# A change to a kernel

A Trainium2 kernel in raw Bass. Each change is traced through the code before it is run; then its result is given, and at the end why.

## The inputs

The reference program's inputs, by name, type and shape:

~~~text
x: float32 [4, 512, 128]
ctx_768: float32 [4, 77, 96]
mask_BxS2_bf1: bool [4, 77]
L0_xattn_Wq: float32 [128, 128]
L0_xattn_bq: float32 [128]
L0_xattn_Wkv: float32 [256, 96]
L0_xattn_bkv: float32 [256]
L0_xattn_Wo: float32 [128, 128]
L0_xattn_bo: float32 [128]
L0_ffn_clip_x: float32 [1]
L0_ffn_clip_down: float32 [1]
L0_ffn_w_gate: float32 [352, 128]
L0_ffn_w_up: float32 [352, 128]
L0_ffn_w_down: float32 [128, 352]
L1_xattn_Wq: float32 [128, 128]
L1_xattn_Wk: float32 [96, 128]
L1_xattn_Wv: float32 [96, 128]
L1_xattn_Wo: float32 [128, 128]
L1_ffn_gate_w: float32 [8, 128]
L1_ffn_gate_b: float32 [8]
L1_ffn_rms_w: float32 [8]
L1_ffn_w1: float32 [8, 128, 256]
L1_ffn_b1: float32 [8, 256]
L1_ffn_w2: float32 [8, 256, 128]
L1_ffn_b2: float32 [8, 128]
~~~

## The kernel

This version passes the check below. Parts that the changes do not touch are left out, as marked.

~~~python
from contextlib import ExitStack
import numpy as np
import concourse.bass as bass
from concourse import mybir
F32 = mybir.dt.float32
F32R = mybir.dt.float32r
BF16 = mybir.dt.bfloat16
U8 = mybir.dt.uint8
ALU = mybir.AluOpType
ACT = mybir.ActivationFunctionType
AX = mybir.AxisListType
B, S, D = 4, 512, 128
NT = S // 128
M, MP = 77, 78
# ... lines 15 to 24 left out
C_VMASK, C_DMASK, C_BQ = 133, 133 + 2 * HW, 133 + 2 * HW + 16
CW = C_BQ + 2
I0 = 352
IT = [128, 128, 96]
# ... lines 29 to 38 left out
ORDER = {
# ... lines 40 to 51 left out
    "DVE": (
# ... lines 53 to 56 left out
        "hround/0 hround/1 hround/2 down/0 lnx/0 hround/3 down/1 q/0 lnx/1 lnx/2 down/2 tok/0/0-1 lnx/3 tok/0/2-7 q/1 tok/0/8-15 twice/0 tok/1/0 "
        "max/0 down/3 tok/1/1-2 q/2 tok/1/3-15 twice/1 tok/2/0-1 max/1 tok/2/2-4 q/3 tok/2/5 on/0 tok/2/6-11 wo/0 tok/2/12-15 twice/2 tok/3/0 ln/0 "
        "tok/3/1 ln/1 ln/2 max/2 tok/3/2 ln/3 tok/3/3-4 x1/0 tok/3/5-6 on/1 tok/3/7 gset/0 tok/3/8-13 wo/1 tok/3/14-15 twice/3 max/3 x1/1 on/2 wo/2 "
        "experts/0 on/3 experts/1 experts/2 experts/3 wo/3 experts/4 experts/5 experts/6 experts/7 experts/8 experts/9 experts/10 experts/11 "
        "experts/12 experts/13 experts/14 experts/15",
    ),
    "PE": (
        "spin0/0 spin0/1 xt/0 spin0/2 spin0/3 q/0 spin0/4 vr0/0 vr0/1 spin0/5 tok/0/0-1 vr0/2 tok/0/2 vr0/3 xt/1 tok/0/3 spin0/6 tok/0/4 q/1 "
        "tok/0/5-6 spin0/7 tok/0/7-15 tok/1/0 max/0 tok/1/1-2 idle/0 key/0/0 xt/2 key/0/1 tok/1/3 key/0/2 tok/1/4-5 q/2 tok/1/6 key/0/3 tok/1/7 "
        "key/0/4 tok/1/8-9 key/0/5 tok/1/10 pv/0/0 key/0/6 tok/1/11-12 key/0/7 tok/1/13 key/0/8-9 tok/1/14 key/0/10 tok/1/15 pv/0/1 key/0/11 max/1 "
        "tok/2/0 pv/0/2 tok/2/1 xt/3 idle/1 tok/2/2 key/1/0 tok/2/3 q/3 key/1/1 tok/2/4 key/1/2 tok/2/5 on/0 key/1/3 tok/2/6-7 key/1/4-5 ot/0 "
        "tok/2/8-9 key/1/6 wo/0 tok/2/10-11 key/1/7-8 tok/2/12 pv/1/0 tok/2/13 key/1/9-10 tok/2/14-15 key/1/11 tok/3/0 max/2 pv/1/1-2 tok/3/1 nt/0 "
        "idle/2 key/2/0 tok/3/2-3 key/2/1 tok/3/4 on/1 tok/3/5 key/2/2-3 tok/3/6-7 key/2/4-5 ot/1 tok/3/8-9 key/2/6 tok/3/10-11 wo/1 tok/3/12-13 "
        "key/2/7-9 pv/2/0 key/2/10 tok/3/14-15 key/2/11 pv/2/1 max/3 wqt/0 pv/2/2 idle/3 nt/1 wqt/1 wqt/2 key/3/0 on/2 key/3/1-2 kt/0 key/3/3-4 ot/2 "
        "key/3/5-6 wo/2 pv/3/0 vr/0 key/3/7 vr/1 key/3/8-9 pv/3/1 key/3/10-11 nt/2 pv/3/2 vr/2 on/3 vr/3 ot/3 wo/3 nt/3",
        "idle/0 down/0 spin1/0 idle/1 dt/0 spin1/1 down/1 spin1/2 down/2 dt/1 spin1/3 spin1/4 xt/0 dt/2 spin1/5 q/0 spin1/6 spin1/7 xt/1 tok/0/0-4 "
        "q/1 tok/0/5-8 xt/2 tok/0/9 down/3 tok/0/10-12 spin1/8 tok/0/13-15 tok/1/0-1 max/0 dt/3 q/2 spin1/9 tok/1/2 key/0/0 idle/2 tok/1/3 key/0/1 "
        "tok/1/4 key/0/2 tok/1/5 key/0/3 tok/1/6 key/0/4 tok/1/7 key/0/5-6 tok/1/8 pv/0/0 key/0/7 tok/1/9 key/0/8 tok/1/10 key/0/9 tok/1/11-12 "
        "key/0/10 tok/1/13-14 key/0/11 tok/1/15 pv/0/1 tok/2/0 max/1 tok/2/1-2 pv/0/2 tok/2/3 xt/3 q/3 tok/2/4 key/1/0 tok/2/5 key/1/1 on/0 key/1/2 "
        "tok/2/6 key/1/3-4 tok/2/7 ot/0 key/1/5 tok/2/8 key/1/6 tok/2/9 wo/0 tok/2/10 key/1/7 tok/2/11 pv/1/0-1 tok/2/12 key/1/8 tok/2/13 key/1/9 "
        "tok/2/14-15 key/1/10 tok/3/0 key/1/11 max/2 tok/3/1-2 pv/1/2 tok/3/3 x1/0 tok/3/4-6 key/2/0 on/1 key/2/1-2 tok/3/7-8 key/2/3-4 ot/1 tok/3/9 "
        "key/2/5 tok/3/10 key/2/6 tok/3/11 wo/1 tok/3/12 key/2/7 tok/3/13 key/2/8 tok/3/14 pv/2/0 key/2/9-10 tok/3/15 pv/2/1 key/2/11 max/3 experts/0 "
        "pv/2/2 x1/1 idle/3 key/3/0-1 on/2 key/3/2-5 ot/2 key/3/6-7 pv/3/0 key/3/8-9 wo/2 key/3/10-11 pv/3/1-2 experts/1 experts/2 on/3 experts/3 "
        "experts/4 ot/3 wo/3 experts/5 experts/6 experts/7 experts/8 experts/9 experts/10 experts/11 experts/12 experts/13 experts/14 experts/15",
    ),
}
def build(nc, a, out):
    with ExitStack() as ctx:
# ... lines 85 to 91 left out
        xn = sb("xn", [128, B * NT, D])
        stats = sb("stats", [128, B, NT, 6])
# ... lines 94 to 99 left out
        ident = cst[:, 0:128]
# ... lines 101 to 107 left out
        wq, wo = wqo[:, 0:2, :], wqo[:, 2:4, :]
        bq = cst[:, C_BQ:C_BQ + 2]
# ... lines 110 to 122 left out
        qhi = sb("qhi", [128, 2, S], F32R)
        qlo = sb("qlo", [128, 2, S], F32R)
# ... lines 125 to 136 left out
        xt = tbuf[:, 0:2 * S].rearrange("p (n c) -> p n c", n=2)
# ... lines 138 to 140 left out
        ot = tbuf[:, 5 * S:6 * S]
        sg = tbuf[:, 2 * S:6 * S].rearrange("p (n c) -> p n c", n=4)
        hq = tbuf[:, :].bitcast(BF16).rearrange("p (b n c) -> p b n c", b=B, n=3)
        sbuf4 = sb("sbuf4", [128, 2 * S])
        dtmp = sbuf4[:, :].rearrange("p (n c) -> p n c", n=2)
# ... lines 146 to 153 left out
        wdT = sb("wdT", [128, 3, D], BF16)
# ... lines 155 to 158 left out
        sdq = sb("sdq", [D, 1])
# ... lines 160 to 182 left out
        xh1, xl1 = qhi, qlo
# ... lines 184 to 187 left out
        tok = [ps(f"ps_tok{i}") for i in range(2)]
        key = [ps(f"ps_key{i}") for i in range(2)]
        acc = [ps(f"ps_acc{i}") for i in range(2)]
        m0 = ps("ps_m0")
        m1 = ps("ps_m1")
        gate_bank, up_bank = tok + acc, key + [m0, m1]
        x_in = [sem(f"x_in{b}") for b in range(B)]
        s_names = (
            "consts_in bo_in ctx_in wkv_in wq_in wqo_in krow_in qrow_in mask_in wffn_in clip_in w1_in w2_in gate_in "
# ... lines 197 to 203 stand in the diff
            "w1_put gelu_ready h_split w2_done yt_copied yT_put y_done out_done"
        )
        q = {n: sem(n) for n in s_names.split()}
        xn_ready = [sem(f"xn_ready{b}") for b in range(B)]
# ... lines 208 to 220 left out
        def order(engine, L):
            jobs = []
            for entry in ORDER[engine][L].split():
                job, b, *parts = entry.split("/")
                lo, _, hi = (parts[0] if parts else "0").partition("-")
                jobs += [(job, int(b), part) for part in range(int(lo), int(hi or lo) + 1)]
            return jobs
        @block.sync
        def _(sp):
# ... lines 230 to 232 left out
            sp.dma_start(wqo[:, 0, :], a["wqo"][:, 0, :]).then_inc(q["wq_in"], 16)
            x_load(1)
            sp.dma_start(wqo[:, 1:4, :], a["wqo"][:, 1:4, :]).then_inc(q["wqo_in"], 16)
# ... lines 236 to 253 left out
            for L in range(2):
# ... lines 255 to 259 left out
                for job, b, part in order("SP", L):
                    u = B * L + b
                    if job == "q":
                        s = u % 3
                        sp.wait_ge(q["q_hi"], u + 1)
                        if u >= 3:
                            sp.wait_ge(q["key_put"], 12 * (u - 2))
                        for g in range(G):
                            r = slice(32 * g, 32 * g + 32)
                            move(qst[0:32, s, g, :], qhi[r, u % 2, :], stack_q[u % 2][g])
                            if b > 0:
                                move(qst[64:96, s, g, :], qhi[r, u % 2, :], stack_q[u % 2][g])
                            if g == 0:
                                sp.wait_ge(q["q_lo"], u + 1)
                            move(qst[32:64, s, g, :], qlo[r, u % 2, :], stack_q[u % 2][g])
# ... lines 275 to 280 left out
            for b in range(B):
                sp.wait_ge(q["y_done"], b + 1)
                sp.dma_start(out[b].rearrange("(p t) d -> p t d", t=NT), xn[:, NT * b:NT * b + NT, :]).then_inc(q["out_done"], 16)
            sp.wait_ge(q["out_done"], 16 * B)
        @block.gpsimd
        def _(pool):
# ... lines 287 to 291 left out
            done(nc.gpsimd.memset(mhalf[:, :], -0.5), "pool_self")
            def rstd_of(n):
# ... lines 294 to 296 left out
                if n in LN_ON_POOL:
                    pool.wait_ge(q["rstd_ready"], n + 1)
                    for t in range(NT):
                        ins = nc.gpsimd.tensor_scalar(xn[:, NT * b + t, :], x[:, NT * b + t, :], mv[:, b, t, 0:1],
                                                      rstd[:, b, t:t + 1], ALU.subtract, ALU.mult)
                    ins.then_inc(xn_ready[b], 1)
# ... lines 303 to 327 left out
            for b in range(B):
                pool.wait_ge(xn_ready[b], 1)
                for t in range(NT):
                    done(nc.gpsimd.tensor_tensor(x[:, NT * b + t, :], x[:, NT * b + t, :], bo[:, :], ALU.add), "xb_set")
# ... lines 332 to 348 left out
            for b in range(2, B):
                v = xn[:, NT * b:NT * b + NT, :]
                pool.wait_ge(q["nt_copied"], b + 1)
                done(nc.gpsimd.tensor_scalar(v, v, rqs[:, 0:1], QMAX, ALU.mult, ALU.min), "pool_self")
                done(nc.gpsimd.tensor_scalar(v, v, -QMAX - 1.0, MAGIC, ALU.max, ALU.add), "xq_pool")
            pool.wait_ge(q["w1_in"], 16)
            done(nc.gpsimd.tensor_copy(w1h[:, :], w1f[:, :]), "pool_self")
            done(nc.gpsimd.tensor_tensor(w1l[:, :], w1f[:, :], w1h[:, :].bitcast(F32), ALU.subtract), "w1_split")
# ... lines 357 to 361 left out
            done(nc.gpsimd.tensor_copy(w2h[:, :], w1f[:, :]), "pool_self")
            done(nc.gpsimd.tensor_tensor(w2l[:, :], w1f[:, :], w2h[:, :].bitcast(F32), ALU.subtract), "w2_split")
            for n in range(3 * B, 4 * B):
                rstd_of(n)
            for b in range(B):
                pool.wait_ge(q["lg_ms"], b + 1)
                done(nc.gpsimd.tensor_scalar(s4[:, 1, :], s4[:, 0, :], 1.0 / E, EPS32, ALU.mult, ALU.add), "pool_self")
# ... lines 369 to 372 left out
        def _(act):
# ... lines 374 to 377 left out
            def weights_transposed(j):
                if j == 0:
                    act.wait_ge(q["clip_in"], 16)
                    act.activation(eclip[:, :], clip[:, :], ACT.Exp, scale=-1.0).then_inc(q["csc_ready"], 1)
                act.wait_ge(q["wqT_put"], j + 1)
                src = tok[j % 2]
                if j < 2:
                    act.activation((wgT, wuT)[j][:, :], src[:, 0:I0], ACT.Identity, bias=magic[:, 0:1]).then_inc(q["wqT_copied"], 1)
                else:
                    act.activation(wdT[:, 0:2, :], src[:, 0:256].rearrange("p (t d) -> p t d", t=2), ACT.Identity, bias=magic[:, 0:1])
                    act.activation(wdT[0:IT[2], 2, :], src[0:IT[2], 256:384], ACT.Identity, bias=magic[0:IT[2], 0:1]).then_inc(q["wqT_copied"], 1)
            def keys_widened(b0, b1):
                for half, src in enumerate((khi, klo)):
                    for hh_ in range(HG):
                        ins = act.activation(kbd[:, half, b0:b1, hh_, :], src[:, b0 * MP:b1 * MP].rearrange("p (b j) -> p b j", b=b1 - b0).bitcast(F32),
                                             ACT.Copy, scale=kmask[:, hh_:hh_ + 1])
                return ins
            def attention(L):
                for job, b, j in order("ACT", L):
                    u = B * L + b
                    if job == "key":
# ... lines 399 to 401 left out
                        act.wait_ge(q["key_put"], n + 1)
                        if u >= 1:
                            act.wait_ge(q["pv_put"], 3 * (u - 1) + j // G + 1)
# ... lines 405 to 410 stand in the diff
                        act.activation(xt[:, u % 2, :], m0[:, :], ACT.Copy).then_inc(q["xt_copied"], 1)
                    if job == "copy":
                        act.wait_ge(q["pv_put"], 3 * (u + 1))
                        if u >= 1:
                            act.wait_ge(q["on_put"], u)
# ... lines 416 to 428 stand in the diff
                                act.wait_ge(q["key_put"], 12 * (u - 2))
                            for g in range(G):
                                act.dma_start(qst[64:96, u % 3, g, :].bitcast(F32), qhi[32 * g:32 * g + 32, u % 2, :].bitcast(F32)
                                              ).then_inc(stack_q[u % 2][g], 16)
                    if job == "ot":
# ... lines 434 to 440 stand in the diff
                            act.wait_ge(q["mt_split"], u)
                        act.activation(mthi[:, :], m0[0:2 * H, :], ACT.Copy).then_inc(q["mt_hi"], 1)
                    if job == "wqt":
# ... lines 444 to 452 left out
                        keys_widened(0, B).then_inc(q["k_split"], 1)
                    if job == "nt":
                        act.wait_ge(q["nt_put"], b + 1)
# ... lines 456 to 464 stand in the diff
                    if job == "hscale":
                        if b == 1:
                            act.wait_ge(q["rq_ready"], 2)
                        act.activation(h0[:, b, :, :], h0[:, b, :, :], ACT.Identity, scale=rqs[:, 1:2], bias=magic[:, 1:2]).then_inc(q["h_scaled"], 1)
                    if job == "hround":
                        if b > 0:
                            act.wait_ge(q["hq_f"], b + 2)
                            act.activation(hq[:, b, :, :], h0[:, b, :, :], ACT.Identity, bias=magic[:, 0:1]).then_inc(q["hq_ready"], 1)
                            continue
                        for n, tt in halves(b):
                            act.wait_ge(q["hq_f"], n)
                            act.activation(hq[:, b, :, tt], h0[:, b, :, tt], ACT.Identity, bias=magic[:, 0:1]).then_inc(q["hq_ready"], 1)
# ... lines 477 to 480 left out
            def x_hi(b):
# ... lines 482 to 487 left out
                act.activation(xh1[:, b % 2, :], m0[:, :], ACT.Copy).then_inc(q["x1_hi"], 1)
            def expert_step(n):
                if n < NH * B:
# ... lines 491 to 495 left out
                    act.activation(hf[:, n % HR, :], (tok + key)[n % 4][:, :], ACT.Gelu, bias=b1[:, n % NH:n % NH + 1]).then_inc(q["gelu_ready"], 1)
                if n % NH == 8 and 2 <= n // NH + 1 < B:
                    x_hi(n // NH + 1)
                if n % NH == HLAG + 1 and n >= NH:
# ... lines 500 to 505 left out
                    act.activation(yt[:, :], acc[b % 2][:, :], ACT.Identity, bias=b2s[:, 0:1]).then_inc(q["yt_copied"], 1)
            attention(0)
            def x_integers(b):
# ... lines 509 to 512 left out
                act.activation(xqt[:, b, :], xn[:, NT * b:NT * b + NT, :].rearrange("p t d -> p (t d)"), ACT.Identity, bias=magic[:, 0:1]
# ... lines 514 to 517 left out
            for n in range(3 * B):
                b, i3 = divmod(n, 3)
                w = IT[i3]
# ... lines 521 to 523 left out
                act.activation(sg[0:w, n % 4, :], gate_bank[n % 4][0:w, :], ACT.Silu, scale=gus[0:w, i3:i3 + 1]).then_inc(q["silu_ready"], 1)
# ... lines 525 to 531 left out
        @block.vector
        def _(dve):
            link_n = [0]
            def link(ins):
# ... lines 536 to 546 stand in the diff
                nc.vector.tensor_scalar(veps[:, b, :], mv[:, b, :, 1], LN_EPS, None, ALU.add).then_inc(q["var_ready"], 1)
            def ln_apply(n):
                b = n % B
                if n in LN_ON_POOL:
                    return
                dve.wait_ge(q["rstd_ready"], n + 1)
# ... lines 553 to 558 stand in the diff
                if L == 0:
                    dve.wait_ge(q["consts_in"], 16)
                    link(nc.vector.tensor_copy(kf[:, :], key[0][:, 0:B * MP]))
                else:
                    dve.wait_ge(q["mask_in"], 32)
                    link(nc.vector.memset(cmask[:, :, M:MP], 0))
                    dve.wait_ge(q["k_split"], 1)
                    link(nc.vector.tensor_tensor(kf[:, :], tok[0][:, 0:B * MP], cmask[:, :, :].rearrange("p b j -> p (b j)"), ALU.mult))
                link(nc.vector.tensor_copy(khi[:, :], kf[:, :]))
                ins = nc.vector.tensor_tensor(klo[:, :], kf[:, :], khi[:, :].bitcast(F32), ALU.subtract)
                if L == 1:
                    ins.then_inc(q["k_parts"], 1)
                else:
                    link(ins)
# ... lines 573 to 576 left out
            def v_blocks(L, b):
# ... lines 578 to 580 left out
                bank = (acc, tok)[L][b % 2]
                src = bank[:, 0:NC * D].rearrange("p (c g x) -> p c g x", c=NC, g=G)
# ... lines 583 to 586 left out
            def extra_mask():
                dve.wait_ge(q["mask_in"], 32)
                row = kextra[96:97, :].rearrange("p (b h j) -> p b h j", b=B, h=HG)
                for hh_ in range(HG):
                    ins = nc.vector.tensor_scalar(row[:, :, hh_, 0:M], cmask[96:97, :, 0:M], -1.0, -NEG, ALU.add, ALU.mult)
                ins.then_inc(q["extra_ready"], 1)
            def weight_scales():
                dve.wait_ge(q["wffn_in"], 80)
                link(nc.vector.memset(wmx[:, :], 1.0))
# ... lines 596 to 598 left out
                link(nc.vector.tensor_reduce(wmx[:, 6:7], wd0[:, :], AX.X, ALU.max, apply_absolute_value=True))
                link(nc.vector.tensor_scalar(wmx[:, :], wmx[:, :], 1.0 / QMAX, None, ALU.mult))
                link(nc.vector.reciprocal(rwm[:, :], wmx[:, :]))
            def weights_rounded():
                for j, w in ((0, wg0), (3, wu0)):
                    for t in range(3):
                        ins = nc.vector.tensor_scalar(w[0:IT[t], t, :], w[0:IT[t], t, :], rwm[0:IT[t], j + t:j + t + 1], MAGIC, ALU.mult, ALU.add)
                ins = nc.vector.tensor_scalar(wd0[:, :], wd0[:, :], rwm[:, 6:7], MAGIC, ALU.mult, ALU.add)
                ins.then_inc(q["wq_rounded"], 1)
            def clip_scales():
                dve.wait_ge(q["csc_ready"], 1)
                link(nc.vector.tensor_scalar(eclip[:, :], eclip[:, :], 1.0, None, ALU.add))
                link(nc.vector.reciprocal(csc[:, :], eclip[:, :]))
                link(nc.vector.tensor_scalar(csc[:, :], csc[:, :], 1.0 / QMAX, None, ALU.mult))
            def attention(L):
                for job, b, j in order("DVE", L):
                    u = B * L + b
                    if job == "tok":
                        n = 16 * u + j
                        g, t = divmod(j, NT)
                        dve.wait_ge(q["tok_put"], n + 1)
                        if j == 0 and u >= 2:
                            dve.wait_ge(q["mt_put"], u - 1)
# ... lines 622 to 631 stand in the diff
                        dve.wait_ge(q["on_put"], u + 1)
                        wide = m0[:, :].rearrange("p (n x) -> p n x", x=32)
                        last = m1[:, :].rearrange("p (n x) -> p n x", x=32)
                        nc.vector.reciprocal(rden[:, :, 0:3], wide[:, :, HW:HW + 3])
                        link(nc.vector.reciprocal(rden[:, :, 3:4], last[:, :, HD:HD + 1]))
                        if u >= 1:
                            dve.wait_ge(q["ot_put"], u)
                        heads = on[:, :, :].rearrange("p t d -> p (t d)").rearrange("p (n h d) -> p n h d", h=HG, d=HD)
                        nc.vector.tensor_tensor(heads[:, :, 0:3, :], wide[:, :, 0:HW].rearrange("p n (h d) -> p n h d", h=3),
                                                rden[:, :, 0:3].unsqueeze(3).broadcast_to([128, NT * G, 3, HD]), ALU.mult)
# ... lines 642 to 647 stand in the diff
                        nc.vector.tensor_tensor(x[:, NT * b:NT * b + NT, :], m1[:, :].rearrange("p (t d) -> p t d", t=NT),
                                                x[:, NT * b:NT * b + NT, :], ALU.add).then_inc(q["x_attended"], 1)
                        dve.wait_ge(q["x_attended"], u + 1)
                        ln_stats(B * (2 * L + 1) + b)
                    if job == "ln":
                        n = B * (2 * L + 1) + b
                        ln_apply(n)
                        if L == 0:
                            dve.wait_ge(xn_ready[b], 2)
                            nc.vector.tensor_reduce(axb[:, 0, b:b + 1], xn[:, NT * b:NT * b + NT, :], AX.XY, ALU.max, apply_absolute_value=True
# ... lines 658 to 662 left out
                    if job == "max":
# ... lines 664 to 667 left out
                        nc.vector.scalar_tensor_tensor(mthl[:, u % 2, :], mthi[:, :].bitcast(F32), mpart, m0[0:2 * H, :],
                                                       ALU.mult, ALU.add).then_inc(q["mt_split"], 1)
                    if job == "lnstat":
                        dve.wait_ge(x_in[b], 16)
                        ln_stats(b)
# ... lines 673 to 680 left out
                    if job == "kt":
                        clip_scales()
                        key_split(1)
# ... lines 684 to 689 stand in the diff
                        dve.wait_ge(q["x_ffn"], b + 1)
                        ln_stats(2 * B + b)
                    if job == "lnx":
# ... lines 693 to 695 left out
                    if job == "gset":
                        dve.wait_ge(q["gate_in"], 80)
                        link(nc.vector.tensor_copy(gwh, gwf[:, :]))
                        nc.vector.tensor_tensor(gwl, gwf[:, :], gwh.bitcast(F32), ALU.subtract)
                        nc.vector.tensor_reduce(b2s[:, :], b2[:, :], AX.X, ALU.add).then_inc(q["b2_summed"], 1)
# ... lines 701 to 704 left out
            def hidden_rounded(b):
# ... lines 706 to 710 left out
                for n, tt in halves(b):
                    v = h0[:, b, :, tt]
                    link(nc.vector.tensor_scalar(v, v, rqs[:, 1:2], QMAX, ALU.mult, ALU.min))
                    nc.vector.tensor_scalar(v, v, -QMAX - 1.0, MAGIC, ALU.max, ALU.add).then_inc(q["hq_f"], 1)
            def x_lo(b):
# ... lines 716 to 721 left out
                nc.vector.tensor_tensor(xl1[:, b % 2, :], m0[:, :], xh1[:, b % 2, :].bitcast(F32), ALU.subtract).then_inc(q["x1_lo"], 1)
            def bc(ap):
                return ap.unsqueeze(2).broadcast_to([128, NT, E])
            def gate_a(b):
# ... lines 726 to 728 left out
                both = m1[:, 0:2 * NT * E].rearrange("p (t s e) -> p t s e", t=NT, s=2)
                link(nc.vector.tensor_tensor(lg[:, :, :], both[:, :, 0, :], gb[:, :].unsqueeze(1).broadcast_to([128, NT, E]), ALU.add))
                link(nc.vector.tensor_tensor(lg[:, :, :], both[:, :, 1, :], lg[:, :, :], ALU.add))
                link(nc.vector.tensor_tensor(lq[:, :, :], lg[:, :, :], lg[:, :, :], ALU.mult))
                nc.vector.tensor_reduce(s4[:, 0, :], lq[:, :, :], AX.X, ALU.add).then_inc(q["lg_ms"], 1)
            def gate_b(b):
                dve.wait_ge(q["lg_r"], b + 1)
                link(nc.vector.tensor_tensor(lg[:, :, :], lg[:, :, :], bc(s4[:, 2, :]), ALU.mult))
                link(nc.vector.tensor_tensor(lg[:, :, :], lg[:, :, :], rw[:, :].unsqueeze(1).broadcast_to([128, NT, E]), ALU.mult))
                link(nc.vector.tensor_scalar(lg[:, :, :], lg[:, :, :], 2.0, None, ALU.mult))
                link(nc.vector.tensor_reduce(s4[:, 3, :], lg[:, :, :], AX.X, ALU.max))
                nc.vector.tensor_tensor(lg[:, :, :], lg[:, :, :], bc(s4[:, 3, :]), ALU.subtract).then_inc(q["lg_d"], 1)
            def gate_c(b):
                dve.wait_ge(q["lg_e"], b + 1)
                link(nc.vector.tensor_reduce(s4[:, 4, :], lq[:, :, :], AX.X, ALU.add))
                link(nc.vector.reciprocal(s4[:, 4, :], s4[:, 4, :]))
                link(nc.vector.tensor_scalar(s4[:, 3, :], s4[:, 4, :], 1e-6, None, ALU.add))
                link(nc.vector.reciprocal(s4[:, 3, :], s4[:, 3, :]))
                link(nc.vector.tensor_tensor(ng[:, b % 2, :], s4[:, 4, :], s4[:, 3, :], ALU.mult))
            def expert_step(n):
                if n < NH * B:
# ... lines 750 to 754 left out
                    nc.vector.tensor_tensor(hl[:, n % HR, :], hf[:, n % HR, :], hh[:, n % HR, :].bitcast(F32), ALU.subtract).then_inc(q["h_split"], 1)
# ... lines 756 to 770 left out
                if n % NH == AT_Y and b >= 1:
                    v = b - 1
                    dve.wait_ge(q["yT_put"], v + 1)
                    for t in range(NT):
                        ins = nc.vector.scalar_tensor_tensor(xn[:, NT * v + t, :], m1[:, 128 * t:128 * t + 128],
                                                             ng[:, v % 2, t:t + 1], x[:, NT * v + t, :], ALU.mult, ALU.add)
                    ins.then_inc(q["y_done"], 1)
            def whole_max(j):
                dve.wait_ge(q["const_set"], 5)
                dve.wait_ge(q["ax_ready"], B)
                link(nc.vector.tensor_reduce(axm[:, j:j + 1], axb[:, j, :], AX.X, ALU.max))
                nc.vector.tensor_scalar(diag[:, :], ident[:, :], axm[:, j:j + 1], None, ALU.mult).then_inc(q["part_max"], 1)
                dve.wait_ge(q["bc_put"], j + 1)
                link(nc.vector.tensor_reduce(gm1[:, j:j + 1], m1[:, 0:128], AX.X, ALU.max))
                link(nc.vector.tensor_scalar(qs[:, j:j + 1], gm1[:, j:j + 1], csc[:, j:j + 1], None, ALU.mult))
# ... lines 786 to 790 left out
            def x_rounded(b):
                v = xn[:, NT * b:NT * b + NT, :]
                dve.wait_ge(q["nt_copied"], b + 1)
                link(nc.vector.tensor_scalar(v, v, rqs[:, 0:1], QMAX, ALU.mult, ALU.min))
                nc.vector.tensor_scalar(v, v, -QMAX - 1.0, MAGIC, ALU.max, ALU.add).then_inc(q["xq_ready"], 1)
# ... lines 796 to 801 left out
            for n in range(3 * B):
                b, i3 = divmod(n, 3)
                w = IT[i3]
                dve.wait_ge(q["silu_ready"], n + 1)
                dve.wait_ge(q["u_put"], n + 1)
                nc.vector.scalar_tensor_tensor(h0[0:w, b, i3, :], up_bank[n % 4][0:w, :], gus[0:w, 3 + i3:4 + i3],
                                               sg[0:w, n % 4, :], ALU.mult, ALU.mult).then_inc(q["h_ready"], 1)
                if i3 == 2:
                    dve.wait_ge(q["h_ready"], n + 1)
                    link(nc.vector.tensor_reduce(axb[:, 1, b:b + 1], h0[:, b, :, :], AX.XY, ALU.max, apply_absolute_value=True))
            whole_max(1)
            nc.vector.tensor_scalar(sdq[:, :], wmx[:, 6:7], qs[:, 1:2], None, ALU.mult).then_inc(q["sd_ready"], 1)
# ... lines 814 to 817 left out
        def _(pe):
            mm = nc.tensor.matmul
            def array_kept_busy(n, bank):
                for _ in range(n):
                    mm(bank[:, :], spin[:, 0:128], spin[:, :], start=True, stop=True)
            def keys(L):
# ... lines 824 to 827 left out
                mm((key[0], tok[0])[L][:, 0:B * MP], wk[:, L, :], ctxt[:, :, 0:MP], start=True, stop=True).then_inc(q["kt_put"], 1)
            def values(L, b):
# ... lines 830 to 838 left out
                bank = (acc, tok)[L][b % 2]
                for c in range(NC):
                    lo = MP // 2 if c == 1 else 0
                    ins = mm(bank[0:ROWS[c], D * c:D * c + D], ctxt[:, b, lo:lo + ROWS[c]], wv[:, L, :], start=True, stop=True)
                ins.then_inc(q["vr_put"], 1)
            def weights_transposed(j):
# ... lines 845 to 849 left out
                if j < 2:
                    w = (wg0, wu0)[j]
                    for t in range(3):
                        ins = nc.tensor.transpose(tok[j][:, 128 * t:128 * t + IT[t]], w[0:IT[t], t, :], ident[0:IT[t], 0:IT[t]])
                    ins.then_inc(q["wqT_put"], 1)
                if j == 2:
                    for t in range(3):
                        ins = nc.tensor.transpose(tok[0][0:IT[t], 128 * t:128 * t + 128], wd0[:, 128 * t:128 * t + IT[t]], ident[:, :])
                    ins.then_inc(q["wqT_put"], 1)
            def down(b):
# ... lines 860 to 880 stand in the diff
                        s, n = u % 3, 16 * u + j
                        g, t = divmod(j, NT)
                        if t == 0:
                            pe.wait_ge(stack_q[u % 2][g], STQ * (u // 2 + 1))
# ... lines 885 to 892 left out
                        mm(tok[n % 2][:, 0:KG], qst[0:MASKROW + 1, s, g, 128 * t:128 * t + 128], kst[0:MASKROW + 1, b, g, :],
                           start=True, stop=True).then_inc(q["tok_put"], 1)
                    if job == "key":
# ... lines 896 to 900 left out
                            pe.wait_ge(q["p_ready"], n - 1)
                        mm(key[n % 2][0:ROWS[c], :], kst[0:KROWS, b, g, PR * c:PR * c + ROWS[c]], qst[0:KROWS, u % 3, g, :],
                           start=True, stop=True).then_inc(q["key_put"], 1)
# ... lines 904 to 913 stand in the diff
                    if job == "on":
                        pe.wait_ge(q["o_copied"], u + 1)
                        m0_free()
                        for t in range(NT):
                            nc.tensor.transpose(m0[:, 128 * t:128 * t + 128], ov[:, 128 * t:128 * t + 128], ident[:, :])
                        m1_free()
                        for t in range(NT):
                            ins = nc.tensor.transpose(m1[:, 128 * t:128 * t + 128], od[:, 128 * t:128 * t + 128], ident[:, :])
                        ins.then_inc(q["on_put"], 1)
                        n_on[0] += 1
                    if job == "ot":
                        m0_free()
                        for t in range(NT):
                            ins = nc.tensor.transpose(m0[:, 128 * t:128 * t + 128], on[:, t, :], ident[:, :])
# ... lines 928 to 938 stand in the diff
                        pe.wait_ge(q["mx_doubled"], u + 1)
                        m0_free()
                        for t in range(NT):
                            both = mx[:, u % 2, t].rearrange("p g s h -> p (g s h)")
                            ins = nc.tensor.transpose(m0[0:2 * H, 128 * t:128 * t + 128], both, ident[:, :])
# ... lines 944 to 956 left out
                        values(0, b)
                    if job == "vr":
                        values(1, b)
# ... lines 960 to 968 stand in the diff
                        m0_free()
                        for t in range(NT):
                            ins = nc.tensor.transpose(m0[:, 128 * t:128 * t + 128], xn[:, NT * b + t, :], ident[:, :])
                        ins.then_inc(q["nt_put"], 1)
# ... lines 973 to 977 left out
            def x_transposed(b):
                pe.wait_ge(xn_ready[b], 4)
                m0_free()
                for t in range(NT):
                    ins = nc.tensor.transpose(m0[:, 128 * t:128 * t + 128], xn[:, NT * b + t, :], ident[:, :])
                ins.then_inc(q["xt1_put"], 1)
                n_x1[0] += 1
            def logits(b):
                pe.wait_ge(q["x1_lo"], b + 1)
                pe.wait_ge(q["b2_summed"], 1)
                m1_free()
                for t in range(NT):
                    tt = slice(128 * t, 128 * t + 128)
                    for j, xs in enumerate((xh1, xl1)):
                        ins = mm(m1[:, 2 * E * t:2 * E * t + 2 * E], xs[:, b % 2, tt], gwhl[:, :, :].rearrange("p s e -> p (s e)"),
# ... lines 993 to 995 left out
            def expert_step(n):
                b, j = divmod(n, NH)
                if n < NH * B:
                    w = slice(128 * j, 128 * j + 128)
                    bank = (tok + key)[n % 4]
# ... lines 1001 to 1009 left out
                    mm(bank[:, :], w1l[:, w], xh1[:, b % 2, :], start=True, stop=False)
                    mm(bank[:, :], w1h[:, w], xl1[:, b % 2, :], start=False, stop=False)
                    mm(bank[:, :], w1h[:, w], xh1[:, b % 2, :], start=False, stop=True).then_inc(q["w1_put"], 1)
                m = n - HLAG
                if 0 <= m < NH * B:
# ... lines 1015 to 1022 left out
                    mm(acc[bm % 2][:, :], w2l[:, w], hh[:, m % HR, :], start=(jm == 0), stop=False)
                    mm(acc[bm % 2][:, :], w2h[:, w], hl[:, m % HR, :], start=False, stop=False)
                    mm(acc[bm % 2][:, :], w2h[:, w], hh[:, m % HR, :], start=False, stop=(jm == NH - 1)).then_inc(q["w2_done"], 1)
                if j == 8 and 2 <= b + 1 < B:
                    x_transposed(b + 1)
                if j == AT_YT and b >= 1:
                    pe.wait_ge(q["yt_copied"], b)
                    m1_free()
                    for t in range(NT):
                        ins = nc.tensor.transpose(m1[:, 128 * t:128 * t + 128], yt[:, 128 * t:128 * t + 128], ident[:, :])
# ... lines 1033 to 1038 left out
            def probs_v(L, b, c):
# ... lines 1040 to 1045 left out
                if c == 0 and u == B:
                    pe.wait_ge(q["x_ffn"], B)
                for g in range(G):
                    ins = mm(acc[c // 2][32 * g:32 * g + 32, :], vbd[0:ROWS[c], u, c, g, :], p[0:ROWS[c], G * c + g, :], start=(c != 1), stop=(c != 0))
                ins.then_inc(q["pv_put"], 1)
            n_on, n_ot, n_xt, n_mt, n_wo, n_q, n_nt, n_x1, n_lg, n_y = ([0] for _ in range(10))
            def m0_free():
                for count, name in ((n_on, "o_normed"), (n_ot, "ot_copied"), (n_xt, "xt_copied"), (n_mt, "mt_split"),
# ... lines 1054 to 1056 left out
            def m1_free():
                for count, name in ((n_on, "o_normed"), (n_wo, "x_attended"), (n_q, "q_lo"), (n_lg, "lg_ms"), (n_y, "y_done")):
                    if count[0]:
                        pe.wait_ge(q[name], count[0])
            def whole_max(j):
                pe.wait_ge(q["part_max"], j + 1)
                mm(m1[:, 0:128], ones[:, :], diag[:, :], start=True, stop=True).then_inc(q["bc_put"], 1)
# ... lines 1064 to 1068 left out
            for n in range(3 * B):
                b, i3 = divmod(n, 3)
                w, lo = IT[i3], 128 * i3
# ... lines 1072 to 1074 left out
                mm(gate_bank[n % 4][0:w, :], wgT[:, lo:lo + w], xqt[:, b, :], start=True, stop=True).then_inc(q["g_put"], 1)
# ... lines 1076 to 1079 left out
                mm(up_bank[n % 4][0:w, :], wuT[:, lo:lo + w], xqt[:, b, :], start=True, stop=True).then_inc(q["u_put"], 1)
# ... lines 1081 to 1140 left out
~~~

## The check

Each version is built for the chip and then run in the instruction-level simulator with its race detector on. The run must end, and the outputs must be finite and agree with the reference within bounds. A version can fail by a data race, a semaphore race, a deadlock, NaN or inf, wrong values, a read of memory that it has not written, or a refusal by the build. The simulator fills memory that was never written with NaN and refuses most reads of bytes that still belong to an earlier tile.

## Change 1, to the kernel above

~~~diff
--- before.py
+++ after.py
@@ -197,7 +197,7 @@
             "const_set spin_set extra_ready v_cleared kt_put k_first k_parts k_split vr_put v_set xb_set "
             "var_ready rstd_ready xt_put xt_copied q_put q_hi q_lo "
             "tok_put tok_maxed mt_put mx_doubled mt_hi mt_split key_put p_ready pv_put o_copied on_put o_normed ot_put ot_copied "
-            "att_put x_attended dve_self pool_self "
+            "d_half ds_half dT_half xf_half ot_half att_half xa_half xn_half xt_half xc_half q_half qh_half att_put x_attended dve_self pool_self "
             "wq_rounded wqT_put wqT_copied sd_ready csc_ready "
             "part_max bc_put nt_put nt_copied ax_ready h_cleared gus_ready xq_ready xq_pool rq_ready xqt_copied g_put u_put silu_ready h_ready "
             "h_scaled hq_f hq_ready d_put d_scaled dT_put x_ffn w1_split w2_split b2_summed xt1_put x1_hi x1_lo lg_put lg_ms lg_r lg_d lg_e "
@@ -405,6 +405,14 @@
                         w = ROWS[j // G]
                         act.activation(p[0:w, j, :], key[n % 2][0:w, :], ACT.Exp, scale=SCALE).then_inc(q["p_ready"], 1)
                     if job == "xt":
+                        if b == 0:
+                            if u >= 2:
+                                act.wait_ge(q["q_put"], u - 1)
+                            act.wait_ge(q["xt_half"], L + 1)
+                            act.activation(xt[:, 0, 0:256], m0[:, 0:256], ACT.Copy).then_inc(q["xc_half"], 1)
+                            act.wait_ge(q["xt_put"], u + 1)
+                            act.activation(xt[:, 0, 256:512], tok[1][:, 256:512], ACT.Copy).then_inc(q["xt_copied"], 1)
+                            continue
                         act.wait_ge(q["xt_put"], u + 1)
                         if u >= 2:
                             act.wait_ge(q["q_put"], u - 1)
@@ -416,13 +424,19 @@
                         act.activation(ov[:, :], acc[0][:, :], ACT.Copy)
                         act.activation(od[:, :], acc[1][:, :], ACT.Copy).then_inc(q["o_copied"], 1)
                     if job == "q":
-                        act.wait_ge(q["q_put"], u + 1)
                         if u >= 2:
                             for g in range(G):
                                 act.wait_ge(stack_q[u % 2][g], STQ * (u // 2))
                         if u == 0:
                             act.wait_ge(q["consts_in"], 16)
-                        act.activation(qhi[:, u % 2, :], m1[:, :], ACT.Identity, bias=bq[:, L:L + 1]).then_inc(q["q_hi"], 1)
+                        if b == 0:
+                            act.wait_ge(q["q_half"], L + 1)
+                            act.activation(qhi[:, 0, 0:256], m1[:, 0:256], ACT.Identity, bias=bq[:, L:L + 1]).then_inc(q["qh_half"], 1)
+                            act.wait_ge(q["q_put"], u + 1)
+                            act.activation(qhi[:, 0, 256:512], tok[1][:, 256:512], ACT.Identity, bias=bq[:, L:L + 1]).then_inc(q["q_hi"], 1)
+                        else:
+                            act.wait_ge(q["q_put"], u + 1)
+                            act.activation(qhi[:, u % 2, :], m1[:, :], ACT.Identity, bias=bq[:, L:L + 1]).then_inc(q["q_hi"], 1)
                         if b == 0:
                             act.wait_ge(q["q_hi"], u + 1)
                             if u >= 3:
@@ -434,7 +448,11 @@
                         act.wait_ge(q["ot_put"], u + 1)
                         if u >= 1:
                             act.wait_ge(q["att_put"], u)
-                        act.activation(ot[:, :], m0[:, :], ACT.Copy).then_inc(q["ot_copied"], 1)
+                        if u == B - 1:
+                            act.activation(ot[:, 0:256], m0[:, 0:256], ACT.Copy).then_inc(q["ot_half"], 1)
+                            act.activation(ot[:, 256:512], m0[:, 256:512], ACT.Copy).then_inc(q["ot_copied"], 1)
+                        else:
+                            act.activation(ot[:, :], m0[:, :], ACT.Copy).then_inc(q["ot_copied"], 1)
                     if job == "max":
                         act.wait_ge(q["mt_put"], u + 1)
                         if u >= 1:
@@ -456,9 +474,14 @@
                         act.wait_ge(q["ax_ready"], b + 1)
                         act.activation(xn[:, NT * b:NT * b + NT, :].rearrange("p t d -> p (t d)"), m0[:, :], ACT.Copy).then_inc(q["nt_copied"], 1)
                     if job == "down":
-                        act.wait_ge(q["d_put"], b + 1)
                         if b == 0:
                             act.wait_ge(q["sd_ready"], 1)
+                            act.wait_ge(q["d_half"], 1)
+                            act.activation(dtmp[:, 0, 0:256], acc[0][:, 0:256], ACT.Copy, scale=sdq[:, 0:1]).then_inc(q["ds_half"], 1)
+                            act.wait_ge(q["d_put"], 1)
+                            act.activation(dtmp[:, 0, 256:512], tok[1][:, 256:512], ACT.Copy, scale=sdq[:, 0:1]).then_inc(q["d_scaled"], 1)
+                            continue
+                        act.wait_ge(q["d_put"], b + 1)
                         if b >= 2:
                             act.wait_ge(q["dT_put"], b - 1)
                         act.activation(dtmp[:, b % 2, :], acc[b % 2][:, :], ACT.Copy, scale=sdq[:, 0:1]).then_inc(q["d_scaled"], 1)
@@ -536,11 +559,13 @@
                 link_n[0] += 1
                 ins.then_inc(q["dve_self"], 1)
                 dve.wait_ge(q["dve_self"], link_n[0])
-            def ln_stats(n):
+            def ln_stats_of(b, tiles):
+                for t in tiles:
+                    ins = nc.vector.bn_stats(stats[:, b, t, :], x[:, NT * b + t, :])
+                return ins
+            def ln_stats(n, tiles=range(NT)):
                 b = n % B
-                for t in range(NT):
-                    ins = nc.vector.bn_stats(stats[:, b, t, :], x[:, NT * b + t, :])
-                link(ins)
+                link(ln_stats_of(b, tiles))
                 for t in range(NT):
                     ins = nc.vector.bn_aggr(mv[:, b, t, :], stats[:, b, t, :])
                 link(ins)
@@ -553,6 +578,8 @@
                 for t in range(NT):
                     ins = nc.vector.tensor_scalar(xn[:, NT * b + t, :], x[:, NT * b + t, :], mv[:, b, t, 0:1],
                                                   rstd[:, b, t:t + 1], ALU.subtract, ALU.mult)
+                    if n in (0, 2 * B) and t == 1:
+                        ins.then_inc(q["xn_half"], 1)
                 ins.then_inc(xn_ready[b], 1)
             def key_split(L):
                 dve.wait_ge(q["kt_put"], L + 1)
@@ -622,10 +649,19 @@
                         nc.vector.tensor_reduce(mx[:, u % 2, t, g, 0, :],
                                                 tok[n % 2][:, 0:KG].rearrange("p (h j) -> p h j", h=HG), AX.X, ALU.max).then_inc(q["tok_maxed"], 1)
                     if job == "q":
-                        dve.wait_ge(q["q_hi"], u + 1)
+                        if b > 0:
+                            dve.wait_ge(q["q_hi"], u + 1)
                         if u >= 2:
                             for g in range(G):
                                 dve.wait_ge(stack_q[u % 2][g], STQ * (u // 2))
+                        if b == 0:
+                            dve.wait_ge(q["qh_half"], L + 1)
+                            nc.vector.scalar_tensor_tensor(qlo[:, 0, 0:256], m1[:, 0:256], bq[:, L:L + 1], qhi[:, 0, 0:256].bitcast(F32),
+                                                           ALU.add, ALU.subtract)
+                            dve.wait_ge(q["q_hi"], u + 1)
+                            nc.vector.scalar_tensor_tensor(qlo[:, 0, 256:512], tok[1][:, 256:512], bq[:, L:L + 1], qhi[:, 0, 256:512].bitcast(F32),
+                                                           ALU.add, ALU.subtract).then_inc(q["q_lo"], 1)
+                            continue
                         nc.vector.scalar_tensor_tensor(qlo[:, u % 2, :], m1[:, :], bq[:, L:L + 1], qhi[:, u % 2, :].bitcast(F32),
                                                        ALU.add, ALU.subtract).then_inc(q["q_lo"], 1)
                     if job == "on":
@@ -642,6 +678,19 @@
                         nc.vector.tensor_tensor(heads[:, :, 3, :], last[:, :, 0:HD],
                                                 rden[:, :, 3:4].broadcast_to([128, NT * G, HD]), ALU.mult).then_inc(q["o_normed"], 1)
                     if job == "wo":
+                        if u == B - 1:
+                            dve.wait_ge(q["xb_set"], NT * B)
+                            dve.wait_ge(q["att_half"], 1)
+                            lo = x[:, NT * b:NT * b + 2, :]
+                            nc.vector.tensor_tensor(lo, m1[:, 0:256].rearrange("p (t d) -> p t d", t=2), lo, ALU.add).then_inc(q["xa_half"], 1)
+                            dve.wait_ge(q["xa_half"], 1)
+                            ln_stats_of(b, range(2))
+                            dve.wait_ge(q["att_put"], u + 1)
+                            hi = x[:, NT * b + 2:NT * b + NT, :]
+                            nc.vector.tensor_tensor(hi, acc[0][:, 256:512].rearrange("p (t d) -> p t d", t=2), hi, ALU.add).then_inc(q["x_attended"], 1)
+                            dve.wait_ge(q["x_attended"], u + 1)
+                            ln_stats(B + b, range(2, NT))
+                            continue
                         dve.wait_ge(q["att_put"], u + 1)
                         if L == 0:
                             dve.wait_ge(q["xb_set"], NT * (b + 1))
@@ -684,6 +733,16 @@
                     if job == "vr":
                         v_blocks(1, b)
                     if job == "down":
+                        if b == 0:
+                            dve.wait_ge(q["dT_half"], 1)
+                            nc.vector.tensor_tensor(x[:, 0:2, :], acc[0][:, 0:256].rearrange("p (t d) -> p t d", t=2), x[:, 0:2, :], ALU.add).then_inc(q["xf_half"], 1)
+                            dve.wait_ge(q["xf_half"], 1)
+                            ln_stats_of(0, range(2))
+                            dve.wait_ge(q["dT_put"], 1)
+                            nc.vector.tensor_tensor(x[:, 2:4, :], tok[1][:, 256:512].rearrange("p (t d) -> p t d", t=2), x[:, 2:4, :], ALU.add).then_inc(q["x_ffn"], 1)
+                            dve.wait_ge(q["x_ffn"], 1)
+                            ln_stats(2 * B, range(2, NT))
+                            continue
                         dve.wait_ge(q["dT_put"], b + 1)
                         v = x[:, NT * b:NT * b + NT, :]
                         nc.vector.tensor_tensor(v, acc[b % 2][:, :].rearrange("p (t d) -> p t d", t=NT), v, ALU.add).then_inc(q["x_ffn"], 1)
@@ -860,21 +919,32 @@
                 if b >= 2:
                     pe.wait_ge(q["x_ffn"], b - 1)
                 for n, tt in halves(b):
+                    bank = tok[1] if b == 0 and n == 2 else acc[b % 2]
                     pe.wait_ge(q["hq_ready"], n)
                     for i3 in range(3):
                         w = IT[i3]
-                        ins = mm(acc[b % 2][:, tt], wdT[0:w, i3, :], hq[0:w, b, i3, tt], start=(i3 == 0), stop=(i3 == 2))
-                ins.then_inc(q["d_put"], 1)
+                        ins = mm(bank[:, tt], wdT[0:w, i3, :], hq[0:w, b, i3, tt], start=(i3 == 0), stop=(i3 == 2))
+                    if b == 0 and n == 1:
+                        ins.then_inc(q["d_half"], 1)
+                    else:
+                        ins.then_inc(q["d_put"], 1)
             def attention(L):
                 for job, b, j in order("PE", L):
                     u = B * L + b
                     if job == "xt":
-                        pe.wait_ge(xn_ready[b], 2 * L + 1)
+                        if b == 0:
+                            pe.wait_ge(q["xn_half"], L + 1)
+                        else:
+                            pe.wait_ge(xn_ready[b], 2 * L + 1)
                         m0_free()
                         if u == 0:
                             pe.wait_ge(q["consts_in"], 16)
                         for t in range(NT):
-                            ins = nc.tensor.transpose(m0[:, 128 * t:128 * t + 128], xn[:, NT * b + t, :], ident[:, :])
+                            if b == 0 and t == 2:
+                                ins.then_inc(q["xt_half"], 1)
+                                pe.wait_ge(xn_ready[b], 2 * L + 1)
+                            bank = tok[1] if b == 0 and t >= 2 else m0
+                            ins = nc.tensor.transpose(bank[:, 128 * t:128 * t + 128], xn[:, NT * b + t, :], ident[:, :])
                         ins.then_inc(q["xt_put"], 1)
                         n_xt[0] += 1
                     if job == "tok":
@@ -904,10 +974,19 @@
                     if job == "pv":
                         probs_v(L, b, j)
                     if job == "q":
+                        if b == 0:
+                            pe.wait_ge(q["xc_half"], L + 1)
+                            pe.wait_ge(q["wq_in"], 16)
+                            if u == B:
+                                pe.wait_ge(q["wqo_in"], 16)
+                            m1_free()
+                            mm(m1[:, 0:256], wq[:, L, :], xt[:, 0, 0:256], start=True, stop=True).then_inc(q["q_half"], 1)
+                            pe.wait_ge(q["xt_copied"], u + 1)
+                            mm(tok[1][:, 256:512], wq[:, L, :], xt[:, 0, 256:512], start=True, stop=True).then_inc(q["q_put"], 1)
+                            n_q[0] += 1
+                            continue
                         pe.wait_ge(q["xt_copied"], u + 1)
                         pe.wait_ge(q["wq_in"], 16)
-                        if u == B:
-                            pe.wait_ge(q["wqo_in"], 16)
                         m1_free()
                         mm(m1[:, :], wq[:, L, :], xt[:, u % 2, :], start=True, stop=True).then_inc(q["q_put"], 1)
                         n_q[0] += 1
@@ -928,11 +1007,18 @@
                         ins.then_inc(q["ot_put"], 1)
                         n_ot[0] += 1
                     if job == "wo":
-                        pe.wait_ge(q["ot_copied"], u + 1)
+                        if u == B - 1:
+                            pe.wait_ge(q["ot_half"], 1)
+                        else:
+                            pe.wait_ge(q["ot_copied"], u + 1)
                         pe.wait_ge(q["wqo_in"], 16)
                         m1_free()
                         for t in range(NT):
-                            ins = mm(m1[:, 128 * t:128 * t + 128], ot[:, 128 * t:128 * t + 128], wo[:, L, :], start=True, stop=True)
+                            if u == B - 1 and t == 2:
+                                ins.then_inc(q["att_half"], 1)
+                                pe.wait_ge(q["ot_copied"], u + 1)
+                            bank = acc[0] if u == B - 1 and t >= 2 else m1
+                            ins = mm(bank[:, 128 * t:128 * t + 128], ot[:, 128 * t:128 * t + 128], wo[:, L, :], start=True, stop=True)
                         ins.then_inc(q["att_put"], 1)
                         n_wo[0] += 1
                     if job == "max":
@@ -960,9 +1046,16 @@
                     if job == "down":
                         down(b)
                     if job == "dt":
-                        pe.wait_ge(q["d_scaled"], b + 1)
+                        if b == 0:
+                            pe.wait_ge(q["ds_half"], 1)
+                        else:
+                            pe.wait_ge(q["d_scaled"], b + 1)
                         for t in range(NT):
-                            ins = nc.tensor.transpose(acc[b % 2][:, 128 * t:128 * t + 128], dtmp[:, b % 2, 128 * t:128 * t + 128], ident[:, :])
+                            if b == 0 and t == 2:
+                                ins.then_inc(q["dT_half"], 1)
+                                pe.wait_ge(q["d_scaled"], 1)
+                            bank = tok[1] if b == 0 and t >= 2 else acc[b % 2]
+                            ins = nc.tensor.transpose(bank[:, 128 * t:128 * t + 128], dtmp[:, b % 2, 128 * t:128 * t + 128], ident[:, :])
                         ins.then_inc(q["dT_put"], 1)
                     if job == "nt":
                         pe.wait_ge(xn_ready[b], 2)
~~~

### Trace

1. The hunks in order.
 - Names: twelve semaphores ending in `_half` (`d_half` to `qh_half`).
 - ACT `xt`, b=0: reads `m0[:, 0:256]`, then `tok[1][:, 256:512]`.
 - ACT `q`, b=0: `m1` low half, then `tok[1]` high half; `qh_half`, `q_hi`.
 - ACT `ot`, u=3: two halves from `m0`.
 - ACT `down`, b=0: `acc[0]` low, `tok[1]` high into `dtmp[:, 0]`.
 - DVE `ln_stats` split; `ln_apply` adds `xn_half` for n=0 and 8.
 - DVE `q` b=0, `wo` u=3 (`m1` low, `acc[0]` high), `down` b=0.
 - PE `down`, `xt`, `q`, `wo`, `dt` counterparts.

2. Names. Every new `q["..."]` (`xn_half`, `xt_half`, `xc_half`, `q_half`, `qh_half`, `ot_half`, `att_half`, `xa_half`, `d_half`, `ds_half`, `dT_half`, `xf_half`) is in the string. The Trainium skill's overview gives 256 semaphores per core, of which some are reserved; the printed list is near a hundred names plus a few per-batch groups, so twelve more should fit.

3. `xn_half`. B=4, so n in (0, 8): the increment sits on t=1 and `xn_ready[b]` on t=3, which are different instructions. PE waits `L + 1`: 1 for u=0 and 2 for u=4. `n in LN_ON_POOL` returns before the increment; its value is left out, so whether 0 or 8 is in it cannot be read. PE reads `xn` tiles 0 and 1 while DVE writes tiles 2 and 3, which are other bytes. Before t=2 PE waits `xn_ready[0]` at 1 or 3, as the old line did.

4. `xt`, u=0. PE writes `m0` columns 0 to 255 and increments `xt_half` on t=1. Tiles 2 and 3 go to `tok[1]` columns 256 to 511. ACT reads `m0` meanwhile: different banks. ACT then waits `xt_put` 1 before touching `tok[1]`. Could a later `m0` write meet the first copy? `m0_free` waits `xt_copied`, incremented by the later ACT instruction, and ACT is a strict FIFO, so the first read is over.

5. `q`, u=0. PE waits `xc_half` 1 and writes `m1` from `xt[:, 0, 0:256]`, with `q_half`; ACT is then reading `tok[1]`, another bank. PE writes `tok[1]` only after `xt_copied` 1, when ACT has read it. ACT waits `q_half`, writes `qhi` low, increments `qh_half`; DVE waits that before reading `m1`, so ACT and DVE are not in `m1` together. DVE waits `q_hi` before its `tok[1]` read, so they are not in `tok[1]` together either. `q_lo` comes on DVE's second instruction; SP and `m1_free` wait it, so both halves of `qlo` stand.

6. Who writes `tok[1]` next? `tok/0/1` (n=1) does. The preceding `tok/0/0` has t=0 and waits `stack_q[0][0]` for `STQ * 1`. That count includes the move of `qlo`, issued after `q_lo` 1, so DVE's `tok[1]` read precedes the count. For u=4 the count is `STQ * 3` and the move follows `q_lo` 5. This closes the next writer even if `KG` exceeds 256 columns.

7. Who wrote or read `tok[1]` before? At u=0 in layer 0, printed users are none: `keys(0)` goes to `key[0]`, `values(0, b)` to `acc`. `spin0/2` and `spin0/3` stand between `xt/0` and `q/0`; their bank is in lines left out. `spin0/7` stands between `tok/0/6` and `tok/0/7`, so a spin on a `tok` bank would already endanger DVE's `tok` reads; the same holds for `spin1/8` between `tok/0/12` and `tok/0/13`. That only suggests another bank for each, and the line itself is unseen.

8. `q`, u=4. ACT writes `xt[:, 0, 0:256]` after `q_put` 3, the last read of slot 0 (u=2). `xt` shares `tbuf` with `hq`: `hq[:, 0]` spans tbuf words 0 to 767, read by `down/0`. ACT waits `xt_half` 2, raised by a PE transpose issued after `down/0`; the Trainium skill's TensorE page says matmuls start and complete in program order, so those reads are over. The `wqo_in` wait, moved into the b=0 branch, still meets u=B=4. `qhi[:, 0]` is rewritten after the `stack_q` waits, which stand before the branch.

9. `down/0`. The two halves carry n=1 and n=2; ACT waits `hq_f` at `b + 2` = 3 for b=1, which agrees with two parts for b=0 and one for each later b. So `d_put` rises once per batch: n=2, then once each. `d_half` rises once. That `halves(0)` cuts at 256 is in an unseen line. Was `tok[1]` still in use? It is `gate_bank[1]`, last at n=9. DVE's h0 product waits `silu_ready` n + 1 up to 12, then `whole_max(1)`, `hq_f` and `hq_ready` follow. ACT's read is therefore past.

10. `dt/0`. ACT reads `acc[0]` low while PE fills `tok[1]`: no shared bank. PE transposes tiles 0 and 1 into `acc[0]` after `ds_half`, so ACT has finished there. Tiles 2 and 3 enter `tok[1]` after `d_scaled` 1, so ACT has finished there too. DVE reads `acc[0]` after `dT_half`, and `tok[1]` after `dT_put`. `down/2` rewrites `acc[0]` after `x_ffn` 1, which comes after both DVE adds. `xt/0` of layer 1 rewrites `tok[1]` after `xn_ready[0]` 3, which needs statistics of the finished `x`.
 Does `idle/1`, between `down/0` and `dt/0`, touch `tok[1]`? Its bank is left out; `idle/2` falls among `tok/1` jobs of the same layer, which speaks against it.

11. Statistics. In `down`, DVE waits `xf_half` before `bn_stats` reads tiles 0 and 1, and `x_ffn` before tiles 2 and 3. The two early `bn_stats` have no link of their own; the link on the last one covers them, as DVE runs in FIFO order. `bn_aggr` then reads all four. The `wo` branch has the same shape with `xa_half` and `x_attended`; its `B + b` = 7 equals the old n for L=0, b=3.

12. `wo/3`. PE waits `ot_half`, writes `m1` 0 to 255, then `att_half`, then `ot_copied` 4, then `acc[0]` 256 to 511. DVE reads `m1` meanwhile. Is ACT done with `acc[0]`? Its read into `ov` precedes `o_copied` 4, which `on/3` waited, and `ot` follows `on`. The next `acc[0]` writer is gate n=2, whose `xqt` rests on `whole_max(0)`, which waits all `ax_ready`; that for b=3 needs `ln/3`, after `x_attended` 4. `xb_set` 16 equals `NT * (b + 1)` for b=3. No cycle: `m1_free` there needs only `o_normed`, `q_lo` and earlier `x_attended`.

13. Legality. DVE instructions take one PSUM input each; the split matmul outputs are 256 or 128 fp32 columns inside one bank; `start=True` in `tok[1]` or `acc[0]` closes over no open group, since each group there is stopped before the next one on the same partitions starts. The `then_inc` on t=1 and t=3 fall on different instructions.

14. Weighing. No printed line leaves a race, a missing wait or a lost count. The riskiest access is the borrowed high half of `tok[1]` in `q/0`, closed by the `stack_q` wait before `tok/0/1`. What remains open is unseen: `LN_ON_POOL`, `halves`, the spin and idle banks, and the job orders left out of the print, ACT's among them. A pass is expected.

Verdict before the run: it passes the check (chance of passing: 82 in 100).

### Result

The version passed the check. It also gave the right result on a Trainium2 chip.

## Why change 1 passed

A near version failed with a data race:

~~~text
PsumBankConflict: PSUM bank conflict (core 0): Activation READ(ps_m0) and the earlier PE WRITE(ps_m0) both use PSUM bank 6, partitions 0-31, and nothing orders them: the earlier instruction is PE instruction #29 and engine Activation is only synchronized with PE instructions through #27.
Prior Instruction I-2648 :  PE Matmult out=[dt.float32@ps_m0_set+384:[[512, 128], [1, 128]]] in=[dt.float32@cst_set:[[199, 128], [1, 128]], dt.float32@xn_set+384:[[2048, 128], [1, 128]]] start_tensor_calc=True stop_tensor_calc=True is_transpose=True tile_size=(128, 128) tile_position=(0, 0)  update:S[xt_put]++1
[cut]
~~~

From that version to this one (the hunks that bear on the fault; 9 others are left out):

~~~diff
--- before.py
+++ after.py
@@ -412,5 +412,5 @@
                             act.activation(xt[:, 0, 0:256], m0[:, 0:256], ACT.Copy).then_inc(q["xc_half"], 1)
                             act.wait_ge(q["xt_put"], u + 1)
-                            act.activation(xt[:, 0, 256:512], m0[:, 256:512], ACT.Copy).then_inc(q["xt_copied"], 1)
+                            act.activation(xt[:, 0, 256:512], tok[1][:, 256:512], ACT.Copy).then_inc(q["xt_copied"], 1)
                             continue
                         act.wait_ge(q["xt_put"], u + 1)
@@ -943,5 +944,6 @@
                                 ins.then_inc(q["xt_half"], 1)
                                 pe.wait_ge(xn_ready[b], 2 * L + 1)
-                            ins = nc.tensor.transpose(m0[:, 128 * t:128 * t + 128], xn[:, NT * b + t, :], ident[:, :])
+                            bank = tok[1] if b == 0 and t >= 2 else m0
+                            ins = nc.tensor.transpose(bank[:, 128 * t:128 * t + 128], xn[:, NT * b + t, :], ident[:, :])
                         ins.then_inc(q["xt_put"], 1)
                         n_xt[0] += 1
~~~

The change could most easily have broken where ACT drains one half of a result while PE produces the other. In `xt` for b=0, PE increments `xt_half` on tile 1 and goes on to tiles 2 and 3 with no wait on ACT's copy. ACT meanwhile reads `m0[:, 0:256]`.

What keeps them apart is `bank = tok[1] if b == 0 and t >= 2 else m0`, together with ACT's second copy from `tok[1][:, 256:512]`.

The near version sent all four tiles to `m0`. Its message names a PE transpose to `ps_m0_set+384` from `xn_set+384`, carrying `xt_put`: tile 3 of batch 0. The ACT read was synchronized only through PE #27, and the write is #29. Likely #27 is tile 1 with `xt_half`, and the read is ACT's first half copy. Columns 0 to 255 and 384 to 511 are disjoint, but the bank is one.

The rule comes from the message and agrees with the Trainium skill's PSUM page: unordered accesses by two engines to one bank and quadrant conflict even at disjoint columns. By that page the near version would raise `PSUM_COLLISION` on a chip if the accesses overlap; not run.

The borrowed bank is safe later because `tok/0/0` waits `STQ * (u // 2 + 1)`, and that count includes moves issued after `q_lo`.

The trace in hindsight. The forecast was right. Step 4 decided it: the two halves of `xt` lie in "different banks", which is exactly what the near version lacked. Steps 5, 10 and 12 close the same pattern for `q`, `dt` and `wo`, and step 6 closes the return of `tok[1]` to its owner.



Step 7 and the end of step 10 inferred the spin and idle banks from job order. Step 3 left `LN_ON_POOL` open and step 9 left the cut made by `halves`. The passing run shows that none of these caused a fault the check reports in this version; it does not print their values. The near run reports only the `m0` pair, and nine of the hunks that lead from it are not printed, so whether its other splits shared a bank is not shown.

To carry over. When a PSUM result is split so that one engine reads the first half while PE writes the second, check that the halves lie in different banks or that a wait separates the accesses. Then check that the borrowed bank's next writer waits for the last reader.
